# Setup transposes of the conv weights and codebook: PSUM staging buffers moved to two banks, within a hand-synchronised conv and vector-quantisation pipeline

A Trainium2 kernel in raw Bass, reviewed for correctness before it was run.

## The reference

~~~python
import numpy as np
import jax
import jax.numpy as jnp
def _softmax(x, axis=-1):
    return jax.nn.softmax(x, axis=axis)
def _gelu(x):
    return jax.nn.gelu(x, approximate=True)
def _silu(x):
    return jax.nn.silu(x)
def _sigmoid(x):
    return jax.nn.sigmoid(x)
def _layernorm(x, axis=-1, eps=1e-5):
    m = jnp.mean(x, axis=axis, keepdims=True)
    v = jnp.var(x, axis=axis, keepdims=True)
    return (x - m) / jnp.sqrt(v + eps)
def _scatter_add(tgt, idx, src, axis=0):
    return tgt.at[idx].add(src)
def _segment_sum(src, seg, n):
    return jax.ops.segment_sum(src, seg, n)
kernel_name = 'mk_conv_preact_d2_conv_nchw128_67c502'
def setup_inputs(seed: int = 0):
    np.random.seed(seed)
    _w = jnp.asarray
    def _rec_inputs():
        import jax
        import jax.numpy as jnp
        _gk = jax.random.key(seed)
        x = -0.000125 + 0.9999 * jax.random.normal(jax.random.fold_in(_gk, 1), (16, 128, 128, 128), jnp.float32)
        return x
    x = _rec_inputs()
    def _L0_conv_setup():
        import jax, jax.numpy as jnp
        import numpy as np
        key = jax.random.key(seed)
        k1, k2 = jax.random.split(key)
        x = jax.random.normal(k1, (16, 128, 128, 128), dtype=jnp.float32)
        weight = jax.random.normal(k2, (128, 128, 3, 3), dtype=jnp.float32)
        return {'x': x, 'weight': weight}
    _L0_conv_all = _L0_conv_setup()
    _L0_conv_in = {k: v for k, v in _L0_conv_all.items() if k in ('weight', )}
    del _L0_conv_all
    def _L1_conv_setup():
        import jax, jax.numpy as jnp
        import numpy as np
        key = jax.random.key(seed)
        k1, k2 = jax.random.split(key)
        z_e = jax.random.normal(k1, (32, 128, 64, 64), dtype=jnp.float32)
        embedding = jax.random.normal(k2, (512, 128), dtype=jnp.float32)
        return {'z_e': z_e, 'embedding': embedding}
    _L1_conv_all = _L1_conv_setup()
    _L1_conv_in = {k: v for k, v in _L1_conv_all.items() if k in ('embedding', )}
    del _L1_conv_all
    return {
        "x": x,
        "L0_conv_weight": _L0_conv_in["weight"],
        "L1_conv_embedding": _L1_conv_in["embedding"],
    }
def reference(x, L0_conv_weight, L1_conv_embedding):
    import jax
    import jax.numpy as jnp
    def _L0_conv_ref(x, weight):
        import jax, jax.numpy as jnp
        import numpy as np
        B, C, H, W = x.shape
        out_ch, in_ch, k, _ = weight.shape
        weight_padded = jnp.pad(weight, ((0, 0), (0, 0), (0, H - k), (0, W - k)))
        X_f = jnp.fft.rfft2(x)
        W_f = jnp.fft.rfft2(weight_padded)
        Y_f = jnp.einsum('bchw,ochw->bohw', X_f, W_f)
        y = jnp.fft.irfft2(Y_f, s=(H, W))
        return y
    def _L1_conv_ref(z_e, embedding):
        import jax, jax.numpy as jnp
        import numpy as np
        B, C, H, W = z_e.shape
        z_flat = jnp.transpose(z_e, (0, 2, 3, 1)).reshape(-1, C)
        dist = jnp.sum(z_flat * z_flat, axis=1, keepdims=True) + jnp.sum(embedding * embedding, axis=1)[None, :] - 2.0 * jnp.einsum('nc,kc->nk', z_flat, embedding)
        indices = jnp.argmin(dist, axis=1)
        z_q = embedding[indices].reshape(B, H, W, C)
        return jnp.transpose(z_q, (0, 3, 1, 2))
    def _gn(v, G=32, eps=1e-5):
        B_, C_, H_, W_ = v.shape
        g = v.reshape(B_, G, C_ // G, H_, W_)
        m = jnp.mean(g, axis=(2, 3, 4), keepdims=True)
        s = jnp.var(g, axis=(2, 3, 4), keepdims=True)
        return ((g - m) / jnp.sqrt(s + eps)).reshape(v.shape)
    def _ln_c(v, eps=1e-6):
        m = jnp.mean(v, axis=1, keepdims=True)
        s = jnp.var(v, axis=1, keepdims=True)
        return (v - m) / jnp.sqrt(s + eps)
    def _ln_t(v, eps=1e-5):
        m = jnp.mean(v, axis=-1, keepdims=True)
        s = jnp.var(v, axis=-1, keepdims=True)
        return (v - m) / jnp.sqrt(s + eps)
    def _to_tokens(v):
        B_, C_, H_, W_ = v.shape
        return v.reshape(B_, C_, H_ * W_).transpose(0, 2, 1)
    def _from_tokens(t, like):
        B_, C_, H_, W_ = like.shape
        return t.transpose(0, 2, 1).reshape(B_, C_, H_, W_)
    x = x + _L0_conv_ref(_gn(x), L0_conv_weight)
    x = x + _L1_conv_ref(_gn(x), L1_conv_embedding)
    return x
_drawn_inputs = setup_inputs
def setup_inputs(seed=0):
    import zlib
    import numpy as np
    out = dict(_drawn_inputs(seed))
    spreads = {}
    factors = {}
    for name, (base, spread) in spreads.items():
        noise = np.random.default_rng([zlib.crc32(name.encode()), seed]).standard_normal(out[name].shape)
        drawn = base * np.exp(spread * noise) if base else spread * noise
        out[name] = jnp.asarray(drawn.astype(out[name].dtype))
    for name, factor in factors.items():
        out[name] = (out[name] * factor).astype(out[name].dtype)
    return out
~~~

## The kernel before

This version failed with a data race:

~~~text
PsumBankConflict: PSUM bank conflict (core 0): DVE READ(ps_idx) and the earlier PE WRITE(ps_idx) both use PSUM bank 4, partitions 0-31, and nothing orders them: the earlier instruction is PE instruction #2 and engine DVE is only synchronized with PE instructions through #1. Two engines may not access one 2048-byte PSUM bank within the same 32-partition quadrant at the same time, reads included and whether or not their bytes overlap (here partitions 0-127 on PE and 0-127 on DVE): the bank is one single-ported RAM per partition and the hardware does not arbitrate. On trn2 the NEFF runs to completion and NRT reports TRAINIUM_NC_ERROR_TYPE_PSUM_COLLISION (NRT_EXEC_COMPLETED_WITH_ERR, code 1004), a colliding read can return corrupted data and a colliding Activation or DVE write is mostly dropped; measured for every pairing of a PE write, an Activation read or write and a DVE read or write in one block, clean across quadrants and across banks. Order the two with a semaphore wait, or put them on different banks. (neuron-cc's scheduler fences such pairs, in a pass concourse does not run; Tile serializes the accesses to each PSUM bank.)
Prior Instruction I-1939 :  PE Matmult out=[dt.float16@ps_idx_set+128:[[1024, 128], [1, 128]]] in=[dt.float16@id16_set:[[128, 128], [1, 128]], dt.float16@ring_set+53248:[[81920, 128], [1, 128]]] start_tensor_calc=True stop_tensor_calc=True is_transpose=True tile_size=(128, 128) tile_position=(0, 0)  update:S[su_pe]++1
[cut]
~~~

~~~python
from contextlib import ExitStack
import numpy as np
import concourse.bass as bass
from concourse import mybir
F32 = mybir.dt.float32
F16 = mybir.dt.float16
I32 = mybir.dt.int32
U32 = mybir.dt.uint32
ALU = mybir.AluOpType
ACT = mybir.ActivationFunctionType
AX = mybir.AxisListType
P = 128
IMGS, H, W = 16, 128, 128
CODES = 512
BLOCKS = CODES // P
TAPS = 9
ROWS = 4
CH = ROWS * W
TILES = CH // P
CPI = H // ROWS
PPI = CPI // 2
PAIRS = IMGS * PPI
HALO = 2
GROUP = 4
EPS = 1e-5
L_STAT = PPI + 1
L_LOAD = L_STAT + 2
L_VQZ = PPI + 1
L_VQ = L_VQZ + 1
RING = L_LOAD + L_VQ + 3
ZS = 128.0
WS = 256.0
C_ID, C_GRP, C_CODE = 0, P, 2 * P
C_ALL = 2 * P + BLOCKS
def constants():
    c = np.zeros((P, C_ALL), np.float32)
    c[:, C_ID:C_ID + P] = np.eye(P)
    c[:, C_GRP:C_GRP + P] = np.kron(np.eye(P // GROUP), np.full((GROUP, GROUP), 1.0 / GROUP))
    c[:, C_CODE:C_CODE + BLOCKS] = np.arange(P)[:, None] + P * np.arange(BLOCKS)[None, :]
    return c
def walk(eng, pair, gn):
    def span(lo, hi, on):
        with eng.Fori(lo, hi) as t:
            pair(t, on)
    front = {"stats1"}
    conv = {"stats1", "convz", "conv", "evac0", "evac1"}
    full = conv | {"vqz", "vq", "out0", "out1", "reuse"}
    with eng.Fori(0, L_STAT - 1) as i:
        pair(i - L_STAT, front)
    gn(1, 0)
    pair(-1, {"stats1", "convz"}, first=True)
    pair(0, conv - {"evac0"})
    pair(1, conv)
    span(2, 15, conv)
    gn(1, 1)
    pair(15, conv, first=True)
    pair(16, conv, mid=0)
    pair(17, conv | {"vqz"})
    pair(18, conv | {"vqz", "vq", "out1"})
    for t in range(19, 21):
        pair(t, full - {"reuse"})
    span(21, 31, full)
    with eng.Fori(1, IMGS - 2) as j:
        gn(1, j + 1)
        pair(PPI * j + 15, full, first=True)
        pair(PPI * j + 16, full, mid=j)
        with eng.Fori(PPI * j + 17, PPI * j + 31) as t:
            pair(t, full)
    late = full - {"stats1"}
    j = IMGS - 2
    gn(1, j + 1)
    pair(PPI * j + 15, late, first=True)
    pair(PPI * j + 16, late, mid=j)
    span(PPI * j + 17, PPI * j + 31, late)
    pair(PAIRS - 1, late - {"convz"})
    tail = {"vqz", "vq", "out0", "out1"}
    pair(PAIRS, tail | {"evac0"}, mid=IMGS - 1)
    span(PAIRS + 1, PAIRS + L_VQZ, tail)
    pair(PAIRS + L_VQZ, tail - {"vqz"})
    pair(PAIRS + L_VQ, {"out0"})
def program(nc, x, weight, embedding, const, out):
    ctx = ExitStack()
    with ctx:
        def sb(name, shape, dt=F32):
            return ctx.enter_context(nc.sbuf_tensor(name, shape, dt))
        def pb(name, shape, dt=F32):
            return ctx.enter_context(nc.psum_tensor(name, shape, dt))
        def sem(name):
            return ctx.enter_context(nc.semaphore(name))
        ring = sb("ring", [P, RING, 2, CH])
        cst = sb("cst", [P, C_ALL])
        id16 = sb("id16", [P, P], F16)
        wT = sb("wT", [P, 2, TAPS, P], F16)
        eT = sb("eT", [P, 2, CODES], F16)
        eR = sb("eR", [P, 2, BLOCKS, P], F16)
        code_bias = sb("code_bias", [P, CODES])
        z32c = [sb(f"z32c{h}", [P, CH]) for h in range(2)]
        zc = [sb(f"zc{h}", [P, 2, ROWS + HALO, W + HALO], F16) for h in range(2)]
        z32v = [sb(f"z32v{h}", [P, CH]) for h in range(2)]
        zv = [sb(f"zv{h}", [P, 2, CH], F16) for h in range(2)]
        scores = [sb(f"scores{k}", [P, CODES]) for k in range(2)]
        best = [sb(f"best{k}", [P, 8]) for k in range(2)]
        place = [sb(f"place{h}", [P, TILES, 8], U32) for h in range(2)]
        idx16 = [sb(f"idx16{h}", [P, TILES], F16) for h in range(2)]
        idx_row = [sb(f"idx_row{h}", [P, CH], F16) for h in range(2)]
        onehot = [sb(f"onehot{h}", [P, BLOCKS, CH], F16) for h in range(2)]
        stat = [None, sb("stat1", [P, CPI, 6]), sb("stat2", [P, CPI, 6])]
        gn_ab = [None, sb("gn_ab1", [P, 2]), sb("gn_ab2", [P, 2])]
        gt = sb("gt", [P, 16])
        small = sb("small", [P, 16])
        conv_scale = small[:, 0:1]
        code_scale = small[:, 1:2]
        def scratch(slot, shape):
            n = int(np.prod(shape))
            names = "abc"[:len(shape)]
            flat = ring[:, slot:slot + 2].rearrange("p s h n -> p (s h n)")[:, 0:n]
            return flat.rearrange(f"p ({' '.join(names)}) -> p {' '.join(names)}",
                                  **{k: v for k, v in zip(names[1:], shape[1:])})
        S0 = L_LOAD + 1
        w_nat = scratch(S0, [P, TAPS])
        w_scaled = scratch(S0 + 2, [TAPS, P])
        w_hi = scratch(S0 + 4, [TAPS, P // 2]).bitcast(F16)
        w_lo = scratch(S0 + 6, [TAPS, P // 2]).bitcast(F16)
        e_nat = scratch(S0 + 8, [BLOCKS, P])
        e_sc = scratch(S0 + 10, [BLOCKS, P])
        diag = scratch(S0 + 12, [BLOCKS, P])
        ones = scratch(S0 + 14, [P])
        ps_conv = [pb(f"ps_conv{h}", [P, CH]) for h in range(2)]
        ps_score = [pb(f"ps_score{k}", [P, CODES]) for k in range(2)]
        ps_idx = pb("ps_idx", [P, CH])
        ps_code = pb("ps_code", [P, CH])
        ps_gn = pb("ps_gn", [P, 512])
        ps_t16 = ps_idx[:, :].bitcast(F16)
        loaded = [sem(f"loaded{h}") for h in range(2)]
        stored = [sem(f"stored{h}") for h in range(2)]
        stat_done = [None, sem("stat1_done"), sem("stat2_done")]
        z32c_done = sem("z32c_done")
        zhc_done = sem("zhc_done")
        zc_done = sem("zc_done")
        hz_done = sem("hz_done")
        hz_used = sem("hz_used")
        conv_done = sem("conv_done")
        x1_done = sem("x1_done")
        z32v_done = sem("z32v_done")
        zhv_done = sem("zhv_done")
        zv_done = sem("zv_done")
        score_done = sem("score_done")
        best_done = sem("best_done")
        place_done = sem("place_done")
        idx_done = sem("idx_done")
        idx_spread = sem("idx_spread")
        row_done = sem("row_done")
        onehot_done = sem("onehot_done")
        code_done = sem("code_done")
        out_done = sem("out_done")
        gn_dve = sem("gn_dve")
        gn_pe = sem("gn_pe")
        gn_act = sem("gn_act")
        gn_ready = [None, sem("gn_ready1"), sem("gn_ready2")]
        in_const, in_w, in_e = sem("in_const"), sem("in_w"), sem("in_e")
        su_dve = sem("su_dve")
        su_pe = sem("su_pe")
        su_pool = sem("su_pool")
        GN_DVE = 11
        xv = x.rearrange("b c (k h r) w -> c b k h (r w)", h=2, r=ROWS)
        ov = out.rearrange("b c (k h r) w -> c b k h (r w)", h=2, r=ROWS)
        def slot(pair, h):
            return ring[:, pair % RING, h, :]
        def gn_turn(k, m):
            if isinstance(m, int) and (k, m) in ((1, 0), (2, IMGS - 1)):
                return 0 if k == 1 else 2 * m + 1
            return 2 * m - 1 if k == 1 else 2 * m + 2
        def hold(eng, s, value):
            if not isinstance(value, int):
                value = eng.to_reg(value)
                eng.wait_ge(su_dve, SU_DONE)
            eng.wait_ge(s, value)
        block = ctx.enter_context(nc.Block())
        @block.sync
        def _(sp):
            sp.dma_start(cst[:, :], const).then_inc(in_const, 16)
            sp.dma_start(w_nat.rearrange("p a b -> p (a b)"),
                         weight.rearrange("o c i j -> o (c i j)")).then_inc(in_w, 16)
            sp.dma_start(e_nat, embedding.rearrange("(b k) c -> k b c", k=P)).then_inc(in_e, 16)
            def load(p, h):
                if not (isinstance(p, int) and p == 0):
                    sp.wait_ge(loaded[h], 16 * p)
                sp.dma_start(slot(p, h), xv[:, p // PPI, p % PPI, h, :]).then_inc(loaded[h], 16)
            def store(p, h):
                sp.wait_ge(out_done, 2 * p + h + 1)
                sp.dma_start(ov[:, p // PPI, p % PPI, h, :], slot(p, h)).then_inc(stored[h], 16)
            for p in range(L_LOAD - L_STAT):
                for h in range(2):
                    load(p, h)
            def pair(t, on, first=False, mid=None):
                for h in range(2):
                    if "stats1" in on and not (isinstance(t, int) and t + L_LOAD >= PAIRS):
                        if "reuse" in on:
                            sp.wait_ge(stored[h], 16 * (t + L_LOAD - RING + 1))
                        load(t + L_LOAD, h)
                    if f"out{h}" in on:
                        store(t - L_VQ if h else t - L_VQ - 1, 1 - h)
            walk_loads(sp, pair, lambda: sp.wait_ge(su_dve, SU_DONE))
            for h in range(2):
                sp.wait_ge(stored[h], 16 * PAIRS)
        @block.scalar
        def _(act):
            def gn(k, m):
                turn = gn_turn(k, m)
                act.wait_ge(gn_dve, GN_DVE * turn + 5)
                nc.scalar.activation(gt[:, 6:7], gt[:, 5:6], ACT.Sqrt).then_inc(gn_act, 1)
            def pair(t, on, first=False, mid=None):
                for h in range(2):
                    if h == 1 and mid is not None:
                        gn(2, mid)
                    if "convz" in on:
                        n = 2 * (t + 1) + h
                        a, b = gn_ab[1][:, 0:1], gn_ab[1][:, 1:2]
                        if first and h == 0:
                            m = (t + 1) // PPI
                            act.wait_ge(gn_ready[1], m + 1)
                            if not (isinstance(t, int) and t < 0):
                                act.wait_ge(zc_done, 3 * n)
                                act.wait_ge(conv_done, n - 1)
                            tail = slot(t + PPI, 1)[:, (ROWS - HALO) * W:CH]
                            nc.scalar.activation(z32c[0][:, 0:HALO * W], tail, ACT.Identity,
                                                 bias=b, scale=a).then_inc(hz_done, 1)
                            act.wait_ge(hz_done, 2 * m + 1)
                            nc.scalar.copy(zc[0][:, 0, 0:HALO, HALO:],
                                           z32c[0][:, 0:HALO * W].rearrange("p (r w) -> p r w", w=W)
                                           ).then_inc(hz_done, 1)
                            act.wait_ge(hz_used, m + 1)
                        elif not (isinstance(t, int) and n < 2):
                            act.wait_ge(zc_done, 3 * n)
                            act.wait_ge(conv_done, n - 1)
                        nc.scalar.activation(z32c[h][:, :], slot(t + 1, h), ACT.Identity,
                                             bias=b, scale=a).then_inc(z32c_done, 1)
                    if f"out{h}" in on:
                        w = 2 * (t - L_VQ) + h - 1
                        act.wait_ge(idx_spread, w + 1)
                        if not (isinstance(t, int) and w < 2):
                            act.wait_ge(onehot_done, w - 1)
                        nc.scalar.copy(idx_row[1 - h][:, :], ps_idx[:, :]).then_inc(row_done, 1)
                    if "convz" in on:
                        act.wait_ge(z32c_done, n + 1)
                        nc.scalar.copy(zc[h][:, 0, HALO:, HALO:],
                                       z32c[h][:, :].rearrange("p (r w) -> p r w", w=W)
                                       ).then_inc(zhc_done, 1)
                    if "vqz" in on:
                        n = 2 * (t - L_VQZ) + h
                        a, b = gn_ab[2][:, 0:1], gn_ab[2][:, 1:2]
                        act.wait_ge(gn_ready[2], (t - L_VQZ) // PPI + 1)
                        if not (isinstance(t, int) and n < 2):
                            act.wait_ge(zv_done, n - 1)
                        nc.scalar.activation(z32v[h][:, :], slot(t - L_VQZ, h), ACT.Identity,
                                             bias=b, scale=a).then_inc(z32v_done, 1)
                        if not (isinstance(t, int) and n < 2):
                            act.wait_ge(score_done, TILES * (n - 1))
                        act.wait_ge(z32v_done, n + 1)
                        nc.scalar.copy(zv[h][:, 0, :], z32v[h][:, :]).then_inc(zhv_done, 1)
            walk(act, pair, gn)
        @block.gpsimd
        def _(pool):
            pool.wait_ge(su_dve, SU_EMAX)
            nc.gpsimd.partition_all_reduce(small[:, 9:10], small[:, 8:9], P,
                                           bass.bass_isa.ReduceOp.max).then_inc(su_pool, 1)
            def pair(t, on, first=False, mid=None):
                for h in range(2):
                    if "convz" in on:
                        n = 2 * (t + 1) + h
                        body = z32c[h][:, :].rearrange("p (r w) -> p r w", w=W)
                        if first and h == 0:
                            m = (t + 1) // PPI
                            hold(pool, hz_done, 2 * m + 2)
                            nc.gpsimd.tensor_tensor(
                                zc[0][:, 1, 0:HALO, HALO:],
                                z32c[0][:, 0:HALO * W].rearrange("p (r w) -> p r w", w=W),
                                zc[0][:, 0, 0:HALO, HALO:], ALU.subtract).then_inc(hz_used, 1)
                        elif not (isinstance(t, int) and n < 2):
                            hold(pool, conv_done, n - 1)
                        if not (first and h == 0):
                            hold(pool, zc_done, 3 * n)
                            nc.gpsimd.tensor_copy(zc[h][:, :, 0:HALO, :],
                                                  zc[1 - h][:, :, ROWS:, :]).then_inc(zc_done, 1)
                        hold(pool, zhc_done, n + 1)
                        nc.gpsimd.tensor_tensor(zc[h][:, 1, HALO:, HALO:], body,
                                                zc[h][:, 0, HALO:, HALO:],
                                                ALU.subtract).then_inc(zc_done, 1)
                        if first and h == 0:
                            hold(pool, hz_used, m + 1)
                            hold(pool, zc_done, 3 * n + 1)
                            for rows in (slice(0, HALO), slice(HALO, HALO + ROWS)):
                                nc.gpsimd.tensor_copy(zc[h][:, :, rows, 0:HALO],
                                                      zc[h][:, :, rows, W:]).then_inc(zc_done, 1)
                        else:
                            hold(pool, zc_done, 3 * n + 2)
                            nc.gpsimd.tensor_copy(zc[h][:, :, HALO:, 0:HALO],
                                                  zc[h][:, :, HALO:, W:]).then_inc(zc_done, 1)
                    if "vqz" in on:
                        n = 2 * (t - L_VQZ) + h
                        if not (isinstance(t, int) and n < 2):
                            hold(pool, score_done, TILES * (n - 1))
                        hold(pool, zhv_done, n + 1)
                        nc.gpsimd.tensor_tensor(zv[h][:, 1, :], z32v[h][:, :], zv[h][:, 0, :],
                                                ALU.subtract).then_inc(zv_done, 1)
            walk(pool, pair, lambda k, m: None)
        @block.tensor
        def _(pe):
            pe.wait_ge(su_dve, SU_SPLIT)
            n = 0
            for tap in range(TAPS):
                for part, src in enumerate((w_hi, w_lo)):
                    if n >= 2:
                        pe.wait_ge(su_dve, SU_SPLIT + n - 1)
                    nc.tensor.transpose(ps_t16[:, (n % 2) * P:(n % 2) * P + P], src[:, tap, :],
                                        id16[:, :]).then_inc(su_pe, 1)
                    n += 1
            for b in range(BLOCKS):
                for part in range(2):
                    pe.wait_ge(su_dve, SU_SPLIT + n - 1)
                    nc.tensor.transpose(ps_t16[:, (n % 2) * P:(n % 2) * P + P], eR[:, part, b, :],
                                        id16[:, :]).then_inc(su_pe, 1)
                    n += 1
            for b in range(BLOCKS):
                mm = nc.tensor.matmul(ps_score[0][:, b * P:(b + 1) * P], ones, diag[:, b, :],
                                      start=True, stop=True)
            mm.then_inc(su_pe, 1)
            pe.wait_ge(su_dve, SU_DONE)
            def gn(k, m):
                turn = gn_turn(k, m)
                grp = cst[:, C_GRP:C_GRP + P]
                pe.wait_ge(gn_dve, GN_DVE * turn + 1)
                nc.tensor.matmul(ps_gn[:, 0:2], grp, gt[:, 0:2], start=True, stop=True).then_inc(gn_pe, 1)
                pe.wait_ge(gn_dve, GN_DVE * turn + 4)
                nc.tensor.matmul(ps_gn[:, 2:3], grp, gt[:, 4:5], start=True, stop=True).then_inc(gn_pe, 1)
            products = [(i, j, wp, zp) for i in range(3) for j in range(3)
                        for wp, zp in ((0, 0), (1, 0), (0, 1))]
            cuts = [0, 7, 14, 21, 27]
            def pair(t, on, first=False, mid=None):
                for h in range(2):
                    if h == 1 and mid is not None:
                        gn(2, mid)
                    u, v = 2 * t + h, 2 * (t - L_VQ) + h
                    w = v - 1
                    has_out = f"out{h}" in on
                    for q in range(TILES):
                        if "vq" in on:
                            if q == 0:
                                pe.wait_ge(zv_done, v + 1)
                            if not (isinstance(t, int) and TILES * v + q < 2):
                                pe.wait_ge(best_done, TILES * v + q - 1)
                            tile = slice(q * P, (q + 1) * P)
                            ps = ps_score[q % 2][:, :]
                            nc.tensor.matmul(ps, zv[h][:, 0, tile], eT[:, 0, :], start=True, stop=False)
                            nc.tensor.matmul(ps, zv[h][:, 0, tile], eT[:, 1, :], start=False, stop=False)
                            nc.tensor.matmul(ps, zv[h][:, 1, tile], eT[:, 0, :],
                                             start=False, stop=True).then_inc(score_done, 1)
                        if "conv" in on:
                            if q == 0:
                                pe.wait_ge(zc_done, 3 * (u + 1))
                                if not (isinstance(t, int) and u < 2):
                                    pe.wait_ge(x1_done, u - 1)
                            for n in range(cuts[q], cuts[q + 1]):
                                i, j, wp, zp = products[n]
                                mm = nc.tensor.matmul(
                                    ps_conv[h][:, :].rearrange("p (r w) -> p r w", w=W),
                                    wT[:, wp, 3 * i + j, :],
                                    zc[h][:, zp, HALO - i:HALO - i + ROWS, HALO - j:HALO - j + W],
                                    start=(n == 0), stop=(n == len(products) - 1))
                            if q == TILES - 1:
                                mm.then_inc(conv_done, 1)
                        if has_out and q == 0:
                            pe.wait_ge(idx_done, w + 1)
                            if not (isinstance(t, int) and w < 1):
                                pe.wait_ge(row_done, w)
                            for r in range(TILES):
                                mm = nc.tensor.matmul(ps_idx[:, r * P:(r + 1) * P],
                                                      idx16[1 - h][:, r:r + 1].to_broadcast([P, P]),
                                                      id16[:, :], start=True, stop=True)
                            mm.then_inc(idx_spread, 1)
                        if has_out and q == 2:
                            pe.wait_ge(onehot_done, w + 1)
                            if not (isinstance(t, int) and w < 1):
                                pe.wait_ge(out_done, w)
                            for b in range(BLOCKS):
                                for part in range(2):
                                    mm = nc.tensor.matmul(
                                        ps_code[:, :], eR[:, part, b, :], onehot[1 - h][:, b, :],
                                        start=(b == 0 and part == 0),
                                        stop=(b == BLOCKS - 1 and part == 1))
                            mm.then_inc(code_done, 1)
            walk(pe, pair, gn)
        @block.vector
        def _(dve):
            v = nc.vector
            steps = [0]
            def link(ins):
                steps[0] += 1
                ins.then_inc(su_dve, 1)
                dve.wait_ge(su_dve, steps[0])
            dve.wait_ge(in_w, 16)
            link(v.tensor_reduce(small[:, 4:5], w_nat.rearrange("p a b -> p (a b)"), AX.X, ALU.max,
                                 apply_absolute_value=True))
            dve.wait_ge(in_e, 16)
            link(v.tensor_reduce(small[:, 5:6], e_nat.rearrange("p a b -> p (a b)"), AX.X, ALU.max,
                                 apply_absolute_value=True))
            link(v.tensor_copy(small[:, 8:9], small[:, 5:6]))
            assert steps[0] == SU_EMAX
            dve.wait_ge(su_pool, 1)
            link(v.tensor_copy(small[:, 5:6], small[:, 9:10]))
            link(v.tensor_scalar(small[:, 4:6], small[:, 4:6], 2.0 ** -100, 2.0 ** 100, ALU.max, ALU.min))
            link(v.tensor_scalar(small[:, 10:12].bitcast(I32), small[:, 4:6].bitcast(I32), 0x7F800000,
                                 None, ALU.bitwise_and))
            link(v.reciprocal(small[:, 6:8], small[:, 10:12]))
            link(v.tensor_scalar(small[:, 6:8], small[:, 6:8], WS, None, ALU.mult))
            link(v.tensor_scalar(conv_scale, small[:, 10:11], 1.0 / (WS * ZS), None, ALU.mult))
            link(v.tensor_scalar(code_scale, small[:, 11:12], 1.0 / WS, None, ALU.mult))
            link(v.tensor_scalar(small[:, 2:3], small[:, 11:12], -0.5 * ZS / WS, None, ALU.mult))
            link(v.tensor_scalar(w_scaled, w_nat.rearrange("p c t -> p t c"), small[:, 6:7], None, ALU.mult))
            link(v.tensor_copy(w_hi, w_scaled))
            link(v.tensor_tensor(w_lo, w_scaled, w_hi, ALU.subtract))
            link(v.tensor_scalar(e_sc, e_nat, small[:, 7:8], None, ALU.mult))
            link(v.tensor_copy(eR[:, 0], e_sc))
            link(v.tensor_tensor(eR[:, 1], e_sc, eR[:, 0], ALU.subtract))
            link(v.tensor_tensor(e_nat, e_sc, e_sc, ALU.mult))
            link(v.tensor_reduce(small[:, 12:16], e_nat, AX.X, ALU.add))
            dve.wait_ge(in_const, 16)
            for b in range(BLOCKS):
                link(v.tensor_scalar(diag[:, b, :], cst[:, C_ID:C_ID + P], small[:, 12 + b:13 + b],
                                     None, ALU.mult))
            link(v.memset(ones, 1.0))
            link(v.memset(best[0][:, :], 3.0e38))
            link(v.memset(best[1][:, :], 3.0e38))
            link(v.tensor_copy(id16[:, :], cst[:, C_ID:C_ID + P]))
            assert steps[0] == SU_SPLIT
            n = 0
            for tap in range(TAPS):
                for part in range(2):
                    dve.wait_ge(su_pe, n + 1)
                    v.tensor_copy(wT[:, part, tap, :], ps_t16[:, (n % 2) * P:(n % 2) * P + P]
                                  ).then_inc(su_dve, 1)
                    n += 1
            for b in range(BLOCKS):
                for part in range(2):
                    dve.wait_ge(su_pe, n + 1)
                    v.tensor_copy(eT[:, part, b * P:(b + 1) * P], ps_t16[:, (n % 2) * P:(n % 2) * P + P]
                                  ).then_inc(su_dve, 1)
                    n += 1
            dve.wait_ge(su_pe, n + 1)
            v.tensor_scalar(code_bias[:, :], ps_score[0][:, :], small[:, 2:3], None,
                            ALU.mult).then_inc(su_dve, 1)
            dve.wait_ge(su_dve, SU_DONE)
            def gn(k, m):
                turn = gn_turn(k, m)
                at = [0]
                def link(ins):
                    at[0] += 1
                    ins.then_inc(gn_dve, 1)
                    hold(dve, gn_dve, GN_DVE * turn + at[0])
                hold(dve, stat_done[k], CPI * (m + 1))
                link(v.bn_aggr(gt[:, 0:2], stat[k][:, :, :].rearrange("p c s -> p (c s)")))
                hold(dve, gn_pe, 2 * turn + 1)
                link(v.tensor_copy(gt[:, 8:10], ps_gn[:, 0:2]))
                link(v.scalar_tensor_tensor(gt[:, 3:4], gt[:, 8:9], -1.0, gt[:, 0:1],
                                            ALU.mult, ALU.add))
                link(v.tensor_tensor(gt[:, 4:5], gt[:, 3:4], gt[:, 3:4], ALU.mult))
                hold(dve, gn_pe, 2 * turn + 2)
                link(v.scalar_tensor_tensor(gt[:, 5:6], ps_gn[:, 2:3], EPS, gt[:, 9:10],
                                            ALU.add, ALU.add))
                hold(dve, gn_act, turn + 1)
                link(v.reciprocal(gt[:, 7:8], gt[:, 6:7]))
                link(v.tensor_tensor(gt[:, 10:11], gt[:, 7:8], gt[:, 7:8], ALU.mult))
                link(v.tensor_tensor(gt[:, 11:12], gt[:, 10:11], gt[:, 5:6], ALU.mult))
                link(v.tensor_scalar(gt[:, 12:13], gt[:, 11:12], -0.5, 1.5, ALU.mult, ALU.add))
                link(v.tensor_tensor(gt[:, 13:14], gt[:, 12:13], gt[:, 7:8], ALU.mult))
                if not (isinstance(m, int) and m == 0):
                    hold(dve, z32c_done if k == 1 else z32v_done, CPI * m)
                link(v.tensor_scalar(gn_ab[k][:, 0:1], gt[:, 13:14], ZS, None, ALU.mult))
                assert at[0] == GN_DVE
                v.scalar_tensor_tensor(gn_ab[k][:, 1:2], gt[:, 8:9], -1.0, gn_ab[k][:, 0:1],
                                       ALU.mult, ALU.mult).then_inc(gn_ready[k], 1)
            def pair(t, on, first=False, mid=None):
                for h in range(2):
                    if h == 1 and mid is not None:
                        gn(2, mid)
                    u, c = 2 * t + h, 2 * (t - L_VQ) + h
                    w = c - 1
                    has_out = f"out{h}" in on
                    def top(q):
                        if "vq" not in on:
                            return
                        hold(dve, score_done, TILES * c + q + 1)
                        if not (isinstance(t, int) and TILES * c + q < 2):
                            hold(dve, place_done, TILES * c + q - 1)
                        v.tensor_tensor_reduce(scores[q % 2][:, :], ps_score[q % 2][:, :],
                                               code_bias[:, :], 1.0, -3.0e38, ALU.add, ALU.max,
                                               best[q % 2][:, 0:1]).then_inc(best_done, 1)
                    def find(q):
                        if "vq" not in on:
                            return
                        hold(dve, best_done, TILES * c + q + 1)
                        v.max_index(place[h][:, q, :], best[q % 2][:, :],
                                    scores[q % 2][:, :]).then_inc(place_done, 1)
                    top(0)
                    if f"evac{h}" in on:
                        e = u - 1
                        x1 = slot(t if h else t - 1, 1 - h)
                        hold(dve, conv_done, e + 1)
                        v.scalar_tensor_tensor(x1, ps_conv[1 - h][:, :], conv_scale, x1,
                                               ALU.mult, ALU.add).then_inc(x1_done, 1)
                    top(1)
                    find(0)
                    if f"evac{h}" in on:
                        hold(dve, x1_done, e + 1)
                        v.bn_stats(stat[2][:, e % CPI, :], x1).then_inc(stat_done[2], 1)
                    if has_out:
                        hold(dve, row_done, w + 1)
                        if not (isinstance(t, int) and w < 2):
                            hold(dve, code_done, w - 1)
                        for b in range(BLOCKS):
                            last = v.tensor_scalar(onehot[1 - h][:, b, :], idx_row[1 - h][:, :],
                                                   cst[:, C_CODE + b:C_CODE + b + 1], None,
                                                   ALU.is_equal)
                        last.then_inc(onehot_done, 1)
                    top(2)
                    find(1)
                    if "stats1" in on:
                        p = t + L_STAT
                        hold(dve, loaded[h], 16 * (p + 1))
                        v.bn_stats(stat[1][:, (2 * p + h) % CPI, :], slot(p, h)
                                   ).then_inc(stat_done[1], 1)
                    top(3)
                    find(2)
                    if has_out:
                        hold(dve, code_done, w + 1)
                        y = slot(t - L_VQ if h else t - L_VQ - 1, 1 - h)
                        v.scalar_tensor_tensor(y, ps_code[:, :], code_scale, y,
                                               ALU.mult, ALU.add).then_inc(out_done, 1)
                    find(3)
                    if "vq" in on:
                        hold(dve, place_done, TILES * (c + 1))
                        if not (isinstance(t, int) and c < 2):
                            hold(dve, idx_spread, c - 1)
                        v.tensor_copy(idx16[h][:, :], place[h][:, :, 0]).then_inc(idx_done, 1)
            walk(dve, pair, gn)
SU_EMAX = 3
SU_SPLIT = 27
SU_DONE = SU_SPLIT + 2 * (TAPS + BLOCKS) + 1
def walk_loads(sp, pair, setup_over):
    with sp.Fori(0, L_STAT) as i:
        pair(i - L_STAT, {"stats1"})
    setup_over()
    with sp.Fori(0, 18) as t:
        pair(t, {"stats1"})
    pair(18, {"stats1", "out1"})
    for t in range(19, 21):
        pair(t, {"stats1", "out0", "out1"})
    with sp.Fori(21, PAIRS - L_LOAD) as t:
        pair(t, {"stats1", "out0", "out1", "reuse"})
    with sp.Fori(PAIRS - L_LOAD, PAIRS + L_VQ) as t:
        pair(t, {"out0", "out1"})
    pair(PAIRS + L_VQ, {"out0"})
def kernel(x, L0_conv_weight, L1_conv_embedding):
    import concourse.bacc as bacc
    from concourse.bass_utils import run_bass_kernel_spmd
    nc = bacc.Bacc("TRN2", target_bir_lowering=False, num_devices=1)
    arrays, args = {}, []
    for name, a in (("x", x), ("weight", L0_conv_weight), ("embedding", L1_conv_embedding),
                    ("const", constants())):
        a = np.ascontiguousarray(a)
        arrays[f"in_{name}"] = a
        args.append(nc.dram_tensor(f"in_{name}", a.shape, mybir.dt.from_np(a.dtype),
                                   kind="ExternalInput").ap())
    args.append(nc.dram_tensor("out_0", x.shape, F32, kind="ExternalOutput").ap())
    program(nc, *args)
    r = run_bass_kernel_spmd(nc, [arrays], core_ids=[0])
    return r.results[0]["out_0"]
~~~

## The change

The kernel runs GroupNorm, a circular 3×3 convolution with a residual, a second GroupNorm and a nearest-code lookup as one software pipeline over 256 pairs of four-row chunks, ordered by hand-placed semaphores. At setup the weights and the codebook are split into fp16 high and low parts and transposed on the tensor engine. This version places the two alternating transpose buffers in separate PSUM banks, borrowed from `ps_idx` and `ps_code`. A transpose into one buffer can then overlap the vector engine's copy out of the other.

~~~diff
--- before.py
+++ after.py
@@ -129,9 +129,9 @@
         ps_score = [pb(f"ps_score{k}", [P, CODES]) for k in range(2)]
         ps_idx = pb("ps_idx", [P, CH])
         ps_code = pb("ps_code", [P, CH])
         ps_gn = pb("ps_gn", [P, 512])
-        ps_t16 = ps_idx[:, :].bitcast(F16)
+        ps_t16 = [ps[:, 0:P // 2].bitcast(F16) for ps in (ps_idx, ps_code)]
         loaded = [sem(f"loaded{h}") for h in range(2)]
         stored = [sem(f"stored{h}") for h in range(2)]
         stat_done = [None, sem("stat1_done"), sem("stat2_done")]
         z32c_done = sem("z32c_done")
@@ -311,15 +311,15 @@
             for tap in range(TAPS):
                 for part, src in enumerate((w_hi, w_lo)):
                     if n >= 2:
                         pe.wait_ge(su_dve, SU_SPLIT + n - 1)
-                    nc.tensor.transpose(ps_t16[:, (n % 2) * P:(n % 2) * P + P], src[:, tap, :],
+                    nc.tensor.transpose(ps_t16[n % 2], src[:, tap, :],
                                         id16[:, :]).then_inc(su_pe, 1)
                     n += 1
             for b in range(BLOCKS):
                 for part in range(2):
                     pe.wait_ge(su_dve, SU_SPLIT + n - 1)
-                    nc.tensor.transpose(ps_t16[:, (n % 2) * P:(n % 2) * P + P], eR[:, part, b, :],
+                    nc.tensor.transpose(ps_t16[n % 2], eR[:, part, b, :],
                                         id16[:, :]).then_inc(su_pe, 1)
                     n += 1
             for b in range(BLOCKS):
                 mm = nc.tensor.matmul(ps_score[0][:, b * P:(b + 1) * P], ones, diag[:, b, :],
@@ -436,15 +436,15 @@
             n = 0
             for tap in range(TAPS):
                 for part in range(2):
                     dve.wait_ge(su_pe, n + 1)
-                    v.tensor_copy(wT[:, part, tap, :], ps_t16[:, (n % 2) * P:(n % 2) * P + P]
+                    v.tensor_copy(wT[:, part, tap, :], ps_t16[n % 2]
                                   ).then_inc(su_dve, 1)
                     n += 1
             for b in range(BLOCKS):
                 for part in range(2):
                     dve.wait_ge(su_pe, n + 1)
-                    v.tensor_copy(eT[:, part, b * P:(b + 1) * P], ps_t16[:, (n % 2) * P:(n % 2) * P + P]
+                    v.tensor_copy(eT[:, part, b * P:(b + 1) * P], ps_t16[n % 2]
                                   ).then_inc(su_dve, 1)
                     n += 1
             dve.wait_ge(su_pe, n + 1)
             v.tensor_scalar(code_bias[:, :], ps_score[0][:, :], small[:, 2:3], None,
~~~

## The check

The check is the build for the chip, then a run in the instruction-level simulator with its race detector on. The run must end, and the outputs must be finite and agree with the reference within bounds. The ways it can end:

A. it passes
B. a data race: two accesses to the same memory (SBUF, PSUM or DRAM) that nothing orders, a PSUM bank conflict among them
C. a semaphore race: a wait that different increments can meet, or an increment or clear that is not ordered with a wait and can change what the wait sees
D. deadlock or hang: instructions wait on each other for ever, whether the build finds the cycle, the simulator stops, or the run times out
E. NaN or inf turns up in an output or on the way
F. wrong values: finite, but they differ from the reference by more than the check allows
G. a read of memory that was never written or still holds another tile's data, or an access out of bounds
H. the build refuses the kernel: no space, an operand or instruction that the hardware rules do not allow, or a check of the builder such as low-precision accumulation
I. the chip stops the program with an error

## The review, before the run

**The edit.** Transpose n writes `ps_t16[n % 2]` and waits for `SU_SPLIT + n - 1`, which means copies 0..n-2 have finished. That covers the last reader of its own bank. Copy n-1 may still run, but it reads the other bank. `ps_idx` and `ps_code` are each [128, 512] fp32, one full bank, and seven of the eight banks are in use. The slice-then-bitcast form gives [128, 128] fp16, as `w_hi` already does. Main-loop use of both banks follows `pe.wait_ge(su_dve, SU_DONE)`. The reported conflict is closed.

**Setup counts.** There are 27 links, matching SU_SPLIT. Adding 26 copies and `code_bias` gives 54, matching SU_DONE. `su_pe` ends at 27, which is what DVE waits for. Scratch uses ring slots 20–35. Before `setup_over`, SP loads only pairs 0–18.

**Safe up to t=17.**
- `loaded[h]` has one DMA in flight, because `load` waits `16 * p` first.
- `gn` makes 11 links, matching GN_DVE, and the turns run 0, 1, 2, 3, 4 in call order.
- `zc_done` rises by 3 per chunk in both the `first` branch and the ordinary one.
- z32c and zc reuse is covered by `zc_done >= 3n` and `conv_done >= n-1`.
- `ps_conv` reuse is covered by `x1_done >= u-1`.
- `best` columns 1–7 are memset before `max_index`.

**Least trusted: the first trip with an output stage, `pair(18, conv | {"vqz", "vq", "out1"})`, h=1.** This code was never reached before, since the earlier version stopped in setup.

- ACT: `convz` comes first, with n = 2·19+1 = 39, so `act.wait_ge(conv_done, n - 1)` needs 38. Convolutions u=0..36 give 37. The 38th is u=37, PE's own convolution at (18, 1). Only after this wait does ACT reach its `out1` block, where `nc.scalar.copy(idx_row[...])` raises `row_done` to 1.
- PE: v=1 and w=0. The q=0 work and the index spread proceed. At q=2 PE meets `pe.wait_ge(onehot_done, w + 1)`, needing 1. The increment of `conv_done` is attached only at `q == TILES - 1`, after that wait.
- DVE: `top(0)`, the evacuation (e=36, `conv_done >= 37` is met), `top(1)`, `find(0)` and `bn_stats` run. Then `hold(dve, row_done, w + 1)` needs 1 before the one-hot is built.

ACT waits for PE's `conv_done` 38. PE waits for DVE's `onehot_done` 1. DVE waits for ACT's `row_done` 1. No other instruction increments any of these. Pool also stops on `conv_done` 38, and SP stops on `out_done`. The cycle does not depend on timing. Every later steady-state step has the same order, so a different start would not avoid it.

**Later places that would also need work.**
- `gn(2, 1)` at t=32, h=1 holds for `z32v_done >= 32`. The 32nd increment is ACT's `vqz` at (32, 1), behind `conv_done >= 66`. That needs PE's q=2 score and `best_done >= 117`. DVE has made only 116 and its next `top(0)` follows this `gn`. This is a second cycle.
- Stores on `stored[h]` are not serialised. At t=21, h=0, the reuse wait is for 16, and three stores on `stored[0]` have been issued. The Trainium skill's page on DMA bandwidth and descriptors warns that DMAs in flight on one semaphore can mix their counts. The run stops before this.

**Numerics.** The hi/lo fp16 split, the power-of-two scaling and the Newton step on the reciprocal square root look sound. No output is stored before the stop.

Chances: A 2%, B 3%, C 3%, D 89%, E 0.5%, F 1%, G 0.5%, H 0.5%, I 0.5%.

Forecast: D.

## The result

The version deadlocked.

~~~text
DeadlockException: Deadlock detected!
simulate(): machine quiescent with 46 timeline(s) still parked — deadlock:
  core 0 I-1443: parked on SemWait { wait: SyncWait { sync_type: semaphore, id: 111, ant_name: Some("conv_done"), wait_mode: sem_ge_imm, wait_value: Some(38), wait_reg: None }, receive_overhead_ns: 8 }
  core 0 I-153: parked on SemWait { wait: SyncWait { sync_type: semaphore, id: 124, ant_name: Some("out_done"), wait_mode: sem_ge_imm, wait_value: Some(1), wait_reg: None }, receive_overhead_ns: 0 }
  core 0 I-2463: parked on DeviceAcquire { device: Engine { engine: PE, component: WAIT_STAGE }, role: OTHER, parts: DeviceParts { mask: 65535, mode: 0 } }
  core 0 I-2463: parked on SemWait { wait: SyncWait { sync_type: semaphore, id: 122, ant_name: Some("onehot_done"), wait_mode: sem_ge_imm, wait_value: Some(1), wait_reg: None }, receive_overhead_ns: 29 }
  core 0 I-2464: parked on DeviceAcquire { device: Engine { engine: PE, component: WAIT_STAGE }, role: OTHER, parts: DeviceParts { mask: 65535, mode: 0 } }
  core 0 I-2465: parked on DeviceAcquire { device: Engine { engine: PE, component: WAIT_STAGE }, role: OTHER, parts: DeviceParts { mask: 65535, mode: 0 } }
  core 0 I-2466: parked on DeviceAcquire { device: Engine { engine: PE, component: WAIT_STAGE }, role: OTHER, parts: DeviceParts { mask: 65535, mode: 0 } }
  core 0 I-2467: parked on DeviceAcquire { device: Engine { engine: PE, component: WAIT_STAGE }, role: OTHER, parts: DeviceParts { mask: 65535, mode: 0 } }
  core 0 I-2468: parked on DeviceAcquire { device: Engine { engine: PE, component: WAIT_STAGE }, role: OTHER, parts: DeviceParts { mask: 65535, mode: 0 } }
  core 0 I-2469: parked on DeviceAcquire { device: Engine { engine: PE, component: WAIT_STAGE }, role: OTHER, parts: DeviceParts { mask: 65535, mode: 0 } }
  core 0 I-2470: parked on DeviceAcquire { device: Engine { engine: PE, component: WAIT_STAGE }, role: OTHER, parts: DeviceParts { mask: 65535, mode: 0 } }
  core 0 I-2478: parked on DeviceAcquire { device: Engine { engine: PE, component: WAIT_STAGE }, r
~~~

## The repair

A later version passed the same check. Against the failing version:

~~~diff
--- before.py
+++ after.py
@@ -213,51 +213,53 @@
                 for h in range(2):
                     if h == 1 and mid is not None:
                         gn(2, mid)
-                    if "convz" in on:
-                        n = 2 * (t + 1) + h
-                        a, b = gn_ab[1][:, 0:1], gn_ab[1][:, 1:2]
-                        if first and h == 0:
-                            m = (t + 1) // PPI
-                            act.wait_ge(gn_ready[1], m + 1)
-                            if not (isinstance(t, int) and t < 0):
-                                act.wait_ge(zc_done, 3 * n)
-                                act.wait_ge(conv_done, n - 1)
-                            tail = slot(t + PPI, 1)[:, (ROWS - HALO) * W:CH]
-                            nc.scalar.activation(z32c[0][:, 0:HALO * W], tail, ACT.Identity,
-                                                 bias=b, scale=a).then_inc(hz_done, 1)
-                            act.wait_ge(hz_done, 2 * m + 1)
-                            nc.scalar.copy(zc[0][:, 0, 0:HALO, HALO:],
-                                           z32c[0][:, 0:HALO * W].rearrange("p (r w) -> p r w", w=W)
-                                           ).then_inc(hz_done, 1)
-                            act.wait_ge(hz_used, m + 1)
-                        elif not (isinstance(t, int) and n < 2):
-                            act.wait_ge(zc_done, 3 * n)
-                            act.wait_ge(conv_done, n - 1)
-                        nc.scalar.activation(z32c[h][:, :], slot(t + 1, h), ACT.Identity,
-                                             bias=b, scale=a).then_inc(z32c_done, 1)
+                    n, c = 2 * (t + 1) + h, 2 * (t - L_VQZ) + h
+                    w = c - 3
                     if f"out{h}" in on:
-                        w = 2 * (t - L_VQ) + h - 1
                         act.wait_ge(idx_spread, w + 1)
                         if not (isinstance(t, int) and w < 2):
                             act.wait_ge(onehot_done, w - 1)
                         nc.scalar.copy(idx_row[1 - h][:, :], ps_idx[:, :]).then_inc(row_done, 1)
+                    if "vqz" in on:
+                        act.wait_ge(gn_ready[2], (t - L_VQZ) // PPI + 1)
+                        if not (isinstance(t, int) and c < 2):
+                            act.wait_ge(zv_done, c - 1)
+                        nc.scalar.activation(z32v[h][:, :], slot(t - L_VQZ, h), ACT.Identity,
+                                             bias=gn_ab[2][:, 1:2], scale=gn_ab[2][:, 0:1]
+                                             ).then_inc(z32v_done, 1)
+                        if not (isinstance(t, int) and c < 2):
+                            act.wait_ge(score_done, TILES * (c - 1))
+                        act.wait_ge(z32v_done, c + 1)
+                        nc.scalar.copy(zv[h][:, 0, :], z32v[h][:, :]).then_inc(zhv_done, 1)
+                    if "convz" in on and first and h == 0:
+                        m = (t + 1) // PPI
+                        act.wait_ge(gn_ready[1], m + 1)
+                        if not (isinstance(t, int) and t < 0):
+                            act.wait_ge(zc_done, 3 * n)
+                        tail = slot(t + PPI, 1)[:, (ROWS - HALO) * W:CH]
+                        nc.scalar.activation(z32c[0][:, 0:HALO * W], tail, ACT.Identity,
+                                             bias=gn_ab[1][:, 1:2], scale=gn_ab[1][:, 0:1]
+                                             ).then_inc(hz_done, 1)
+                        if not (isinstance(t, int) and t < 0):
+                            act.wait_ge(conv_done, n - 1)
+                        act.wait_ge(hz_done, 2 * m + 1)
+                        nc.scalar.copy(zc[0][:, 0, 0:HALO, HALO:],
+                                       z32c[0][:, 0:HALO * W].rearrange("p (r w) -> p r w", w=W)
+                                       ).then_inc(hz_done, 1)
+                        act.wait_ge(hz_used, m + 1)
                     if "convz" in on:
+                        if not (isinstance(t, int) and n < 2) and not (first and h == 0):
+                            act.wait_ge(zc_done, 3 * n)
+                        nc.scalar.activation(z32c[h][:, :], slot(t + 1, h), ACT.Identity,
+                                             bias=gn_ab[1][:, 1:2], scale=gn_ab[1][:, 0:1]
+                                             ).then_inc(z32c_done, 1)
+                    if "convz" in on:
+                        if not (isinstance(t, int) and n < 2):
+                            act.wait_ge(conv_done, n - 1)
                         act.wait_ge(z32c_done, n + 1)
                         nc.scalar.copy(zc[h][:, 0, HALO:, HALO:],
                                        z32c[h][:, :].rearrange("p (r w) -> p r w", w=W)
                                        ).then_inc(zhc_done, 1)
-                    if "vqz" in on:
-                        n = 2 * (t - L_VQZ) + h
-                        a, b = gn_ab[2][:, 0:1], gn_ab[2][:, 1:2]
-                        act.wait_ge(gn_ready[2], (t - L_VQZ) // PPI + 1)
-                        if not (isinstance(t, int) and n < 2):
-                            act.wait_ge(zv_done, n - 1)
-                        nc.scalar.activation(z32v[h][:, :], slot(t - L_VQZ, h), ACT.Identity,
-                                             bias=b, scale=a).then_inc(z32v_done, 1)
-                        if not (isinstance(t, int) and n < 2):
-                            act.wait_ge(score_done, TILES * (n - 1))
-                        act.wait_ge(z32v_done, n + 1)
-                        nc.scalar.copy(zv[h][:, 0, :], z32v[h][:, :]).then_inc(zhv_done, 1)
             walk(act, pair, gn)
         @block.gpsimd
         def _(pool):
@@ -266,6 +268,13 @@
                                            bass.bass_isa.ReduceOp.max).then_inc(su_pool, 1)
             def pair(t, on, first=False, mid=None):
                 for h in range(2):
+                    if "vqz" in on:
+                        n = 2 * (t - L_VQZ) + h
+                        if not (isinstance(t, int) and n < 2):
+                            hold(pool, score_done, TILES * (n - 1))
+                        hold(pool, zhv_done, n + 1)
+                        nc.gpsimd.tensor_tensor(zv[h][:, 1, :], z32v[h][:, :], zv[h][:, 0, :],
+                                                ALU.subtract).then_inc(zv_done, 1)
                     if "convz" in on:
                         n = 2 * (t + 1) + h
                         body = z32c[h][:, :].rearrange("p (r w) -> p r w", w=W)
@@ -296,13 +305,6 @@
                             hold(pool, zc_done, 3 * n + 2)
                             nc.gpsimd.tensor_copy(zc[h][:, :, HALO:, 0:HALO],
                                                   zc[h][:, :, HALO:, W:]).then_inc(zc_done, 1)
-                    if "vqz" in on:
-                        n = 2 * (t - L_VQZ) + h
-                        if not (isinstance(t, int) and n < 2):
-                            hold(pool, score_done, TILES * (n - 1))
-                        hold(pool, zhv_done, n + 1)
-                        nc.gpsimd.tensor_tensor(zv[h][:, 1, :], z32v[h][:, :], zv[h][:, 0, :],
-                                                ALU.subtract).then_inc(zv_done, 1)
             walk(pool, pair, lambda k, m: None)
         @block.tensor
         def _(pe):
~~~

## Which parts matter

Each of these was run through the same check:

- only the part of the repair at lines 269 to 269 (from `if "convz" in on:`) of the failing version: failed with a data race ("RaceCondition: Single-core race (core 0) / WRITE(zv0) without proper synchronization with prior op READ(zv0) which is PE instruction #1011, but this WRITE is only synchronized with PE instructions through #981. / Prior Instruction I-2486 :  PE Matmult out=[dt.float32@ps_score0_set:[[512, 128], [1, 512]]] in=[dt.float16@eT_set:[[1024, 128], [1, 512]], dt.float16@zv0_set+512:[[1024, 128], [1, 128]]] start_tensor_calc=False stop_tensor_calc=True tile_size=(128, 128) tile_position=(0, 0)  update:S[score_done]++1")
- the repair without its part at lines 249 to 260 (from `if "vqz" in on:`) of the failing version: failed with a data race ("RaceCondition: Single-core race (core 0) / WRITE(z32v0) without proper synchronization with prior op READ(z32v0) which is Pool instruction #118, but this WRITE is only synchronized with Pool instructions through #117. / Prior Instruction I-1566 :  PL TensorTensor wait:S[zhv_done]>=1 out=[dt.float16@zv0_set+512:[[1024, 128], [1, 512]]] in=[dt.float32@z32v0_set:[[512, 128], [1, 512]], dt.float16@zv0_set:[[1024, 128], [1, 512]]] op=AluOpType.subtract  update:S[zv_done]++1")
- the repair without its part at lines 299 to 305 (from `if "vqz" in on:`) of the failing version: failed with a data race ("RaceCondition: Single-core race (core 0) / READ(zv0) without proper synchronization with prior op WRITE(zv0) which is Pool instruction #122, but this READ is only synchronized with Pool instructions through #118. / Prior Instruction I-1411 :  PL TensorTensor wait:S[zhv_done]>=1 out=[dt.float16@zv0_set+512:[[1024, 128], [1, 512]]] in=[dt.float32@z32v0_set:[[512, 128], [1, 512]], dt.float16@zv0_set:[[1024, 128], [1, 512]]] op=AluOpType.subtract  update:S[zv_done]++1")
- only the part of the repair at lines 216 to 239 (from `if "convz" in on:`) of the failing version: deadlocked, as before
- only the part of the repair at lines 249 to 260 (from `if "vqz" in on:`) of the failing version: deadlocked, as before
- only the part of the repair at lines 299 to 305 (from `if "vqz" in on:`) of the failing version: deadlocked, as before

## Why

**The fault.** Three engines wait in a ring at `pair(18, conv | {"vqz", "vq", "out1"})`, h=1, the first half-step with an output stage. There, w is 0.

- ACT reaches `convz` first. With n = 2·19+1 = 39, `act.wait_ge(conv_done, n - 1)` needs 38. `.then_inc(row_done, 1)` stands after it in ACT's program.
- PE meets `pe.wait_ge(onehot_done, w + 1)` at q == 2, needing 1. The `conv_done` increment stands after it, at `q == TILES - 1`. Convolutions u=0..36 have given 37; u=37, this half-step's own, would give the 38th.
- DVE meets `hold(dve, row_done, w + 1)`, needing 1. `last.then_inc(onehot_done, 1)` stands after it.

So ACT waits for PE, PE for DVE and DVE for ACT. Each of the three semaphores is raised only by the engine named here.

**The message.** It shows a wait for `conv_done` at 38, PE on `onehot_done` at 1, and a wait for `out_done` at 1, which is SP's `store(0, 0)`. The printed list does not name the engine of I-1443. Pool also waits for `conv_done` 38 here, through `hold(pool, conv_done, n - 1)`. The text is cut off before any `row_done` wait, so ACT's and DVE's places come from the code.

The edit to `ps_t16` has nothing to do with the ring. It got the run past setup, so this older order was reached.

**What removes it.** On ACT, the `out{h}` block now stands before every `conv_done` wait of its half-step. At w = 0 its only wait, `idx_spread`, is met by PE at q == 0. `row_done` therefore rises, DVE builds the one-hot, PE passes q == 2, and `conv_done` reaches 38 at q == 3.

This is a cure. The guard on `zc`, `conv_done >= n - 1`, still stands before ACT's copies into it. The guard on `z32c`, `zc_done >= 3n`, still stands before its activation.

Moving `vqz` up on ACT breaks a second ring, which no run shows by itself. At t=32, h=1, DVE's `gn(2, 1)` holds for `z32v_done` 32. In the old order that increment stands behind ACT's wait for `conv_done` 66. PE's 66th convolution stands behind its q == 2 score, which needs `best_done` 117. DVE has made 116, and its next `top(0)` follows `gn`. Moving only the `out` block would, by this count, stop there (not run).

**What the partial runs decide.** Each move is a removal plus an insertion, and every partial run splits at least one move.

- Lines 216–239 alone delete every increment of `z32c_done`. Lines 249–260 alone delete those of `z32v_done` and `zhv_done`. Lines 299–305 alone delete those of `zv_done`. Each deadlocked, as such a program must, so these runs say nothing about order.
- The insertion at 269 alone, or the repair without 299–305, makes Pool do `vqz` twice. The repair without 249–260 makes ACT do it twice. All three raced on `zv0` or `z32v0`.

They show that each old `vqz` block must go when its new copy is inserted.

**Not settled.** No run keeps Pool in its old order beside the new ACT order. Pool raises neither `row_done`, `conv_done` nor `onehot_done`, so its move does not open the reported ring. Nor is there a run that leaves `conv_done` ahead of the `z32c` activation. With the `out` and `vqz` blocks moved, that later wait looks like added overlap, not part of the cure.

## On a chip

A chip would hang too: the waits and increments stand in the same program order on each engine, so the ring closes whatever the timing. This rests on the code and on the Trainium skill's page "Debugging Trainium Hangs", which names unsatisfiable semaphore waits as a cause of kernel hangs.

## The review in hindsight

The review was right in letter and in cause. The deciding step placed each wait against the increment that stands behind it on the same engine: "Only after this wait does ACT reach its `out1` block", then the `conv_done` increment "attached only at `q == TILES - 1`, after that wait". Its values 38 and 1 are the ones in the message, as is SP stopping on `out_done`.

The second ring at `gn(2, 1)` fits the repair, which moves ACT's `vqz` ahead of the `conv_done` wait, though no run isolates it.

One flaw is real. Under "Later places that would also need work" the review lists the unserialised stores on `stored[h]`. The repair leaves SP untouched and passes, so the check did not require that work. The count itself holds: at t=21, h=0, three stores on `stored[0]` have been issued and the wait is for 16. It should have been separated from what the check would report.

## What to carry to other kernels

When an edit gets a hand-synchronised kernel past an early failure, walk the first step that uses every stage, and the first of each special step such as one with a `gn` in its middle, because their order has never been exercised. For each wait, list which increments stand after it on the same engine, then follow those semaphores across engines to see whether the chain returns. In a software pipeline, put the block that feeds the current step's consumers ahead of the block that waits for the current step's last result. Move such a block whole, with its own waits, and check again that each guard still precedes the write it protects: the runs with a copy left behind raced, and the runs with only the removal deadlocked.
